# A change to a kernel

A Trainium2 kernel in raw Bass. Each change is traced through the code before it is run; then its result is given, and at the end why.

## The inputs

The reference program's inputs, by name, type and shape:

~~~text
dense_ctx: float32 [512, 16]
ids: int32 [512, 32]
tbl_0: float32 [12500, 16]
tbl_1: float32 [1000, 16]
tbl_2: float32 [12500, 16]
tbl_3: float32 [1250, 16]
tbl_4: float32 [1000, 16]
tbl_5: float32 [125000, 16]
tbl_6: float32 [1000, 16]
tbl_7: float32 [12500, 16]
tbl_8: float32 [125000, 16]
tbl_9: float32 [12500, 16]
tbl_10: float32 [1000, 16]
tbl_11: float32 [12500, 16]
tbl_12: float32 [1000, 16]
tbl_13: float32 [1250, 16]
tbl_14: float32 [1000, 16]
tbl_15: float32 [1250, 16]
tbl_16: float32 [1250, 16]
tbl_17: float32 [1250, 16]
tbl_18: float32 [1000, 16]
tbl_19: float32 [12500, 16]
tbl_20: float32 [125000, 16]
tbl_21: float32 [1000, 16]
tbl_22: float32 [1250, 16]
tbl_23: float32 [12500, 16]
tbl_24: float32 [12500, 16]
tbl_25: float32 [125000, 16]
tbl_26: float32 [125000, 16]
tbl_27: float32 [1000, 16]
tbl_28: float32 [125000, 16]
tbl_29: float32 [12500, 16]
tbl_30: float32 [12500, 16]
tbl_31: float32 [12500, 16]
W_top1: float32 [272, 512]
b_top1: float32 [512]
W_top2: float32 [512, 256]
b_top2: float32 [256]
W_top3: float32 [256, 1]
L0_rec_W0: float32 [128, 1024]
L0_rec_b0: float32 [128]
L0_rec_W1: float32 [128, 2048]
L0_rec_b1: float32 [128]
L0_rec_W2: float32 [128, 2048]
L0_rec_b2: float32 [128]
~~~

## The kernel

This version passes the check below. Lines that stand in the diff are not repeated here, as marked.

~~~python
from contextlib import ExitStack
import numpy as np
import concourse.bass as bass
from concourse import mybir
F32 = mybir.dt.float32
F32R = mybir.dt.float32r
I32 = mybir.dt.int32
ALU = mybir.AluOpType
ACT = mybir.ActivationFunctionType
AX = mybir.AxisListType
P = 128
B, F, E = 512, 32, 16
O = 128
G = O // 2
D = 16
N1, N2 = 512, 256
Q = P // F
C = 512
BC = C // E
JC = BC // Q
CHUNKS = B // BC
S0 = [0, 8, 1, 9]
T = F * G // P
T0 = 4
TD, QD = 4, 1
REPS = 3
# ... lines 27 to 52 stand in the diff
        def sb(name, shape, dt=F32):
            return ctx.enter_context(nc.sbuf_tensor(name, shape, dt))
        def ps(name):
            return ctx.enter_context(nc.psum_tensor(name, [P, 512], F32))
        def sem(name):
# ... lines 58 to 102 stand in the diff
        s_stage = sem("s_stage")
        s_whigh = sem("s_whigh")
        s_wlow = sem("s_wlow")
        s_cb = sem("s_cb")
# ... lines 107 to 118 stand in the diff
        s_m1 = sem("s_m1")
        s_hid1 = sem("s_hid1")
        s_m2 = sem("s_m2")
        s_hid2 = sem("s_hid2")
        s_hid2b = sem("s_hid2b")
        s_m3 = sem("s_m3")
# ... lines 125 to 138 stand in the diff
        def loads(i, k):
            return 16 * ((Q + 1) * (i + 1) - (k == 0))
        def still(c):
            v = scratch[c, 0:F, :]
            return bass.AP(v.tensor, v.offset, [[0, Q], [C, F], [1, C]])
        def windows(c, row, tiles):
            v = scratch[c, row:row + F, :]
            return bass.AP(v.tensor, v.offset, [[C, F], [2 * C, tiles], [1, C]])
        @block.sync
        def _(sp):
            sp.dma_start(ids_sb[:, :], ids).then_inc(s_ids, 16)
            sp.dma_start(base_sb[:, :], base).then_inc(s_ids, 16)
            sp.dma_start(w0_sb[:, :, :], w0a).then_inc(s_w0, 16)
            sp.dma_start(w0t_sb[:, :, :], w0b).then_inc(s_w0, 16)
# ... lines 153 to 159 stand in the diff
                    sp.dma_start(scratch[c, F * rep:F * rep + F, :].rearrange("r (q n) -> q r n", q=Q),
                                 emb[:, k, :, :].rearrange("p j e -> p (j e)")).then_inc(s_store, 16)
                sp.wait_ge(s_store, 16 * REPS * (c + 1))
            def load(c, k, t0, t1, done):
                for q in range(Q):
# ... lines 165 to 204 stand in the diff
                for j in range(JC):
                    nc.gpsimd.indirect_dma_start(
# ... lines 207 to 234 stand in the diff
            for part, tiles in ((slice(F, G), slice(0, 1)), (slice(G, P), slice(0, 1)), (slice(0, P), slice(1, T0))):
# ... lines 236 to 248 stand in the diff
                    if first:
                        dve.wait_ge(s_start[g], 16 * (Q if g else Q + 1))
                    if not first:
                        dve.wait_ge(s_used0, NG0 * (c - 1) + g + 1)
                    nc.vector.tensor_tensor(prod0[:, GT * g:GT * g + GT, :], x_rot[:, k, GT * g:GT * g + GT, :],
                                            twice(near), ALU.mult).then_inc(s_made0, 1)
                if not first:
# ... lines 256 to 276 stand in the diff
                nc.vector.tensor_reduce(feat[part, layer // 2, bass.ds(c * BC, BC)],
                                        kept[part, layer // 2, :].rearrange("p (b e) -> p b e", e=E),
                                        AX.X, ALU.add).then_inc(s_feat[layer], 1)
# ... lines 280 to 325 stand in the diff
                if not first:
                    act.wait_ge(s_feat[layer], c)
                relu(kept[KEEP[layer], layer // 2, :], layer, KEEP[layer]).then_inc(s_kept[layer], 1)
            def layer0(c, first):
# ... lines 330 to 383 stand in the diff
        @block.tensor
        def _(pe):
            def layer0(c, first):
                if not first:
                    pe.wait_ge(s_kept[0], c)
                for g in range(NG0 - 1):
                    pe.wait_ge(s_made0, NG0 * c + g + 1)
                    for t in range(GT * g, GT * g + GT):
                        mm = nc.tensor.matmul(y[0][:, :], w0_sb[:, t, :], prod0[:, t, :], start=t == 0, stop=False)
                    mm.then_inc(s_used0, 1)
# ... lines 394 to 425 stand in the diff
                    if n >= 2:
                        pe.wait_ge(s_hid1, n - 1)
                    cols, total = slice(P * n, P * n + P), m[n % 2][:, rows]
                    nc.tensor.matmul(total, top1_sb[:, 0, cols], feat[:, 0, rows], start=True, stop=False)
                    nc.tensor.matmul(total, top1_sb[:, 1, cols], feat[:, 1, rows], start=False, stop=False)
                    nc.tensor.matmul(total, top1d_sb[:, cols], dense_sb[:, rows],
                                     start=False, stop=True).then_inc(s_m1, 1)
            def mlp1_last():
# ... lines 434 to 439 stand in the diff
                    cols, total = slice(P * n, P * n + P), side[:, n, 0:LAST]
                    nc.tensor.matmul(total, top1_sb[:, 0, cols], feat[:, 0, rows], start=True, stop=False)
                    nc.tensor.matmul(total, top1d_sb[:, cols], dense_sb[:, rows], start=False, stop=False)
                pe.wait_ge(s_feat[2], CHUNKS)
                for n in range(N1 // P):
                    cols, total = slice(P * n, P * n + P), side[:, n, 0:LAST]
                    mm = nc.tensor.matmul(total, top1_sb[:, 1, cols], feat[:, 1, rows], start=False, stop=True)
                mm.then_inc(s_m1, 1)
            def mlp2(lot):
                a, b = LOTS[lot]
                for n in range(N2 // P):
# ... lines 451 to 488 stand in the diff
def kernel(**inputs):
    import concourse.bacc as bacc
    from concourse.bass_utils import run_bass_kernel_spmd
    a = {k: np.asarray(v) for k, v in inputs.items()}
    tables = [a[f"tbl_{f}"] for f in range(F)]
    first_row = np.cumsum([0] + [t.shape[0] for t in tables[:-1]]).astype(np.int32)
    p = np.arange(P)
    shift = np.array(S0)[p // F][:, None] + 2 * np.arange(T)[None, :]
    f12 = (shift + (p % F)[:, None]) % F
    pair12 = f12 * G + (p % G)[:, None]
    r0 = (p % F)[:, None] + 0 * f12[:, :T0]
    w0 = a["L0_rec_W0"].T
    w1 = np.roll(a["L0_rec_W1"], G, axis=0).T
    b1 = np.roll(a["L0_rec_b1"], G)
    w12 = np.stack([w1[pair12], a["L0_rec_W2"].T[pair12]], axis=1).reshape(P, 2, NG, GT, O)
    arrays = {
        "ids": a["ids"].reshape(CHUNKS, Q, JC, F).transpose(1, 3, 0, 2).reshape(P, B // Q),
        "base": np.repeat(np.tile(first_row, Q)[:, None], JC, axis=1),
        "tables": np.concatenate(tables, axis=0),
        "dense": np.concatenate([a["dense_ctx"].T, np.ones((1, B), np.float32)]),
# ... lines 509 to 516 stand in the diff
        "top2": a["W_top2"],
        "bias2": a["b_top2"].reshape(N2 // P, P).T,
        "top3": a["W_top3"].reshape(N2 // P, P).T,
    }
    nc = bacc.Bacc("TRN2", target_bir_lowering=False, num_devices=1)
    feeds, args = {}, []
    for name, v in arrays.items():
        v = np.ascontiguousarray(v)
        feeds[f"in_{name}"] = v
        args.append(nc.dram_tensor(f"in_{name}", v.shape, mybir.dt.from_np(v.dtype), kind="ExternalInput").ap())
    args.append(nc.dram_tensor("scratch", (CHUNKS, REPS * F, C), F32, kind="Internal").ap())
    args.append(nc.dram_tensor("out_y", (1, B), F32, kind="ExternalOutput").ap())
    dlrm_tower(nc, *args)
    r = run_bass_kernel_spmd(nc, [feeds], core_ids=[0])
    return r.results[0]["out_y"].reshape(B, 1)
~~~

## The check

Each version is built for the chip and then run in the instruction-level simulator with its race detector on. The run must end, and the outputs must be finite and agree with the reference within bounds. A version can fail by a data race, a semaphore race, a deadlock, NaN or inf, wrong values, a read of memory that it has not written, or a refusal by the build. The simulator fills memory that was never written with NaN and refuses most reads of bytes that still belong to an earlier tile.

## Change 1, to the kernel above

~~~diff
--- before.py
+++ after.py
@@ -27,26 +27,54 @@
 GT = 2
 NG = T // GT
 NG0 = T0 // GT + 1
-PLAIN = [g for g in range(NG) if g % 2 == 0]
-SPLIT = [g for g in range(NG) if g % 2 == 1]
-NP, NS = len(PLAIN), len(SPLIT)
-USE = [0, 2, 1, 4, 3, 6, 5, 7]
-PLAIN_RING = 4
-ROUGH_RING = 2
-PARTS_RING = 4
-assert sorted(USE) == sorted(PLAIN + SPLIT) == list(range(NG)) and NG - 1 in SPLIT and NG // 2 - 1 in SPLIT
-assert 2 * NP % PLAIN_RING == 2 * NS % ROUGH_RING == 2 * NS % PARTS_RING == 0
+KINDS = ["SPSDSSDP", "SPDSPSDS"]
+USE = [[1, 0, 2, 3, 4, 7, 5, 6], [1, 2, 0, 3, 4, 6, 5, 7]]
+ALL = [(layer, g) for layer in range(2) for g in range(NG)]
+OF = {kind: [x for x in ALL if KINDS[x[0]][x[1]] == kind] for kind in "PSD"}
+SPLIT = [x for x in ALL if x not in OF["P"]]
+RING = {"P": 2,
+        "rough S": 2,
+        "rough D": 1,
+        "parts S": 4,
+        "parts D": 1}
+assert all(sorted(order) == list(range(NG)) for order in USE)
+assert all(len(OF[buf[-1]]) % n == 0 for buf, n in RING.items())
+EARLY = 3
+SLOTS = 3
+STEPS = CHUNKS + 1
+LAST_STEP = STEPS - 1
+assert (STEPS - 5) % SLOTS == 0
 LOTS = [(0, (CHUNKS - 2) * BC), ((CHUNKS - 2) * BC, B)]
 LAST = LOTS[1][1] - LOTS[1][0]
+MLP_AFTER = CHUNKS - 3
+assert LOTS[0][1] == (MLP_AFTER + 1) * BC
+def kind_of(layer, g):
+    return KINDS[layer][g]
+def slot(buf, layer, g):
+    return OF[buf[-1]].index((layer, g)) % RING[buf]
+def last_user(buf, s, edge, layer, g):
+    same, ring = OF[buf[-1]], RING[buf]
+    n = same.index((layer, g))
+    while True:
+        n -= ring
+        back, (l, j) = -(n // len(same)), same[n % len(same)]
+        if edge is None or edge == LAST_STEP:
+            if not (edge and back == 0 and l == 0):
+                return s - back - l, l, j
+        elif edge - back < 0:
+            return None
+        elif edge - back - l >= 0:
+            return s - back - l, l, j
+def made(c, layer, g):
+    return NG * c + g + 1
 def used(c, layer, g):
-    return 2 * NG * c + NG * layer + USE.index(g) + 1
-def plain(c, layer, k):
-    return 2 * NP * c + NP * layer + k + 1
-def split(c, layer, k):
-    return 2 * NS * c + NS * layer + k + 1
-def before(groups, ring, layer, k):
-    n = len(groups) * layer + k - ring
-    return (0 if n >= 0 else 1, *divmod(n % (2 * len(groups)), len(groups)))
+    return NG * c + USE[layer].index(g) + 1
+def high_done(c, layer, g):
+    same = [j for l, j in SPLIT if l == layer]
+    return len(same) * c + same.index(g) + 1
+def low_done(c, layer, g):
+    same = [j for l, j in OF[kind_of(layer, g)] if l == layer]
+    return len(same) * c + same.index(g) + 1
 def dlrm_tower(nc, ids, base, tables, dense, w0a, w0b, w0d, w_plain, w_split, cin_bias,
                top1, top1d, top2, bias2, top3, scratch, out):
     with ExitStack() as ctx:
@@ -58,45 +86,52 @@
             return ctx.enter_context(nc.semaphore(name))
         ids_sb = sb("ids_sb", [P, B // Q], I32)
         base_sb = sb("base_sb", [P, JC], I32)
-        rows_sb = sb("rows_sb", [P, 2, JC], I32)
-        emb = sb("emb", [P, 2, JC, E])
-        x_still = sb("x_still", [P, 2, C])
-        x_rot = sb("x_rot", [P, 2, T, C])
+        rows_sb = sb("rows_sb", [P, SLOTS, JC], I32)
+        emb = sb("emb", [P, SLOTS, JC, E])
+        x_still = sb("x_still", [P, C])
+        x_rot = sb("x_rot", [P, SLOTS, T, C])
         prod0 = sb("prod0", [P, T0 + 1, C])
-        prod = sb("prod", [P, PLAIN_RING, GT, C])
-        rough = sb("rough", [P, ROUGH_RING, GT, C])
-        high = sb("high", [P, PARTS_RING, GT, C], F32R)
-        low = sb("low", [P, PARTS_RING, GT, C], F32R)
+        prod = sb("prod", [P, RING["P"], GT, C])
+        rough = sb("rough", [P, RING["rough S"], GT, C])
+        high = {kind: sb(f"high_{kind}", [P, RING[f"parts {kind}"], GT, C], F32R) for kind in "SD"}
+        low = {kind: sb(f"low_{kind}", [P, RING[f"parts {kind}"], GT, C], F32R) for kind in "SD"}
         w0_sb = sb("w0_sb", [P, T0, O])
-        w0t_sb = sb("w0t_sb", [P, T0, O])
         w0d_sb = sb("w0d_sb", [P, O])
-        wp_sb = sb("wp_sb", [P, 2, NP, GT, O])
-        w_high = sb("w_high", [P, 2, NS, GT, O], F32R)
-        w_low = sb("w_low", [P, 2, NS, GT, O], F32R)
-        w_stage = x_rot[:, 1, T - 2 * NS * GT * O // C:, :].rearrange("p t n -> p (t n)")
+        wp_sb = sb("wp_sb", [P, len(OF["P"]), GT, O])
+        w_high = sb("w_high", [P, len(SPLIT), GT, O], F32R)
+        w_low = sb("w_low", [P, len(SPLIT), GT, O], F32R)
         cb_sb = sb("cb_sb", [P, 3])
-        top1_sb = sb("top1_sb", [P, 2, N1])
-        top1d_sb = sb("top1d_sb", [D + 1, N1])
-        top2_sb = sb("top2_sb", [P, N1 // P, N2])
+        kept = sb("kept", [P, 2, C])
+        feat = sb("feat", [P, 2, B])
         top3_sb = sb("top3_sb", [P, N2 // P])
         b2_sb = sb("b2_sb", [P, N2 // P])
-        kept = sb("kept", [P, 2, C])
-        feat = sb("feat", [P, 2, B])
-        dense_sb = sb("dense_sb", [D + 1, B])
-        hid1 = sb("hid1", [P, N1 // P, LOTS[0][1]])
-        hid2 = sb("hid2", [P, N2 // P, LOTS[0][1]])
-        y_sb = sb("y_sb", [1, B])
+        before_x = x_rot[:, 2, T // 2:, :].rearrange("p t n -> p (t n)")
+        w0t_sb = before_x[:, 0:T0 * O].rearrange("p (t o) -> p t o", o=O)
+        w_stage = before_x[:, T0 * O:T0 * O + len(SPLIT) * GT * O]
+        after_x = x_rot[:, MLP_AFTER % SLOTS, :, :].rearrange("p t n -> p (t n)")
+        parts = {}
+        for name, size in (("top1", 2 * N1), ("top1d", N1), ("top2", N1 // P * N2), ("dense", B),
+                           ("hid1", N1 // P * LOTS[0][1]), ("hid2", N2 // P * LOTS[0][1]), ("y", B)):
+            parts[name], after_x = after_x[:, 0:size], after_x[:, size:]
+        top1_sb = parts["top1"].rearrange("p (k n) -> p k n", n=N1)
+        top1d_sb = parts["top1d"][0:D + 1, :]
+        top2_sb = parts["top2"].rearrange("p (k n) -> p k n", n=N2)
+        dense_sb = parts["dense"][0:D + 1, :]
+        hid1 = parts["hid1"].rearrange("p (n b) -> p n b", b=LOTS[0][1])
+        hid2 = parts["hid2"].rearrange("p (n b) -> p n b", b=LOTS[0][1])
+        y_sb = parts["y"][0:1, :]
         side = ctx.enter_context(nc.psum_tensor("side", [P, N1 // P, 512], F32))
         y = [side[:, 0, :], side[:, 1, :], ps("y2")]
-        h = [ps(f"h{k}") for k in range(2)]
-        x_near = ps("x_near")
-        m = [side[:, 2, :], side[:, 3, :], y[0]]
+        x_near = side[:, 2, :]
+        h = [side[:, 3, :], ps("h1")]
+        rough_d = ctx.enter_context(nc.psum_tensor("rough_d", [P, GT, C], F32))
+        m = [x_near, y[0]]
         s_ids = sem("s_ids")
         s_rows = sem("s_rows")
-        s_gather = [sem("s_gather0"), sem("s_gather1")]
+        s_gather = [sem(f"s_gather{k}") for k in range(SLOTS)]
         s_store = sem("s_store")
         s_start = [sem("s_start0"), sem("s_start1")]
-        s_x = [[sem(f"s_x{a}{b}") for b in range(2)] for a in range(2)]
+        s_x = [[sem(f"s_x{a}{b}") for b in range(2)] for a in range(SLOTS)]
         s_w0 = sem("s_w0")
         s_w0ready = sem("s_w0ready")
         s_wp = sem("s_wp")
@@ -107,12 +142,11 @@
         s_top = sem("s_top")
         s_made0 = sem("s_made0")
         s_used0 = sem("s_used0")
-        s_plain = sem("s_plain")
-        s_rough = sem("s_rough")
-        s_high = sem("s_high")
-        s_low = sem("s_low")
+        s_made = [sem("s_made1"), sem("s_made2")]
+        s_high = [sem("s_high1"), sem("s_high2")]
+        s_low = {kind: [sem(f"s_low{kind}{n}") for n in (1, 2)] for kind in "SD"}
+        s_used = [sem("s_used1"), sem("s_used2")]
         s_near = sem("s_near")
-        s_used = sem("s_used")
         s_h = [sem("s_h0"), sem("s_h1")]
         s_kept = [sem(f"s_kept{k}") for k in range(3)]
         s_feat = [sem(f"s_feat{k}") for k in range(3)]
@@ -125,14 +159,14 @@
         s_ysb = sem("s_ysb")
         s_out = sem("s_out")
         block = ctx.enter_context(nc.Block())
-        def over_chunks(eng, step):
-            step(0, 0, 0, True, None)
-            step(1, 0, 1, False, None)
-            with eng.Fori(1, CHUNKS // 2 - 1) as i:
-                step(i * 2, i, 0, False, None)
-                step(i * 2 + 1, i, 1, False, None)
-            step(CHUNKS - 2, CHUNKS // 2 - 1, 0, False, 0)
-            step(CHUNKS - 1, CHUNKS // 2 - 1, 1, False, 1)
+        def over_steps(eng, step):
+            for s in range(2):
+                step(s, 0, s, s)
+            with eng.Fori(0, (STEPS - 5) // SLOTS) as j:
+                for s in range(2, 2 + SLOTS):
+                    step(j * SLOTS + s, j + s // SLOTS, s % SLOTS, None)
+            for s in range(STEPS - 3, STEPS):
+                step(s, s // SLOTS, s % SLOTS, s)
         KEEP = [slice(0, G), slice(G, P), slice(0, P)]
         HAND = [slice(G, P), slice(0, G)]
         SHIFT16 = slice(F * QD, F * QD + F)
@@ -153,7 +187,7 @@
             sp.dma_start(w0d_sb[SHIFT16, :], w0d).then_inc(s_w0, 16)
             sp.dma_start(cb_sb[:, :], cin_bias).then_inc(s_cb, 16)
             sp.dma_start(w_stage, w_split).then_inc(s_stage, 16)
-            sp.dma_start(wp_sb[:, :, :, :, :], w_plain).then_inc(s_wp, 16)
+            sp.dma_start(wp_sb[:, :, :, :], w_plain).then_inc(s_wp, 16)
             def store(c, i, k):
                 sp.wait_ge(s_gather[k], 16 * JC * (i + 1))
                 for rep in range(REPS):
@@ -165,40 +199,50 @@
                     sp.dma_start(x_rot[F * q:F * q + F, k, t0:t1, :],
                                  windows(c, S0[q] + 2 * t0, t1 - t0)).then_inc(done, 16)
             def fetch(c, i, k, half, prior):
+                if half == 0:
+                    sp.dma_start(x_still[:, :], still(c)).then_inc(s_x[k][0], 16)
                 if prior:
-                    sp.wait_ge(s_rough, split(c - 2, 1, (half + 1) * NS // 2 - 1))
-                if half == 0:
-                    sp.dma_start(x_still[:, k, :], still(c)).then_inc(s_x[k][0], 16)
+                    sp.wait_ge(s_made[1], made(c - SLOTS, 1, (half + 1) * NG // 2 - 1))
                 load(c, k, half * T // 2, (half + 1) * T // 2, s_x[k][half])
             store(0, 0, 0)
-            sp.dma_start(x_still[:, 0, :], still(0)).then_inc(s_start[0], 16)
+            sp.dma_start(x_still[:, :], still(0)).then_inc(s_start[0], 16)
             load(0, 0, 0, GT, s_start[0])
             load(0, 0, GT, T0 + 1, s_start[1])
             load(0, 0, T0 + 1, T // 2, s_x[0][0])
             fetch(0, 0, 0, 1, False)
             store(1, 0, 1)
+            sp.wait_ge(s_made0, NG0)
             fetch(1, 0, 1, 0, False)
+            fetch(1, 0, 1, 1, False)
+            store(2, 0, 2)
+            sp.wait_ge(s_near, 1)
+            fetch(2, 0, 2, 0, False)
             sp.wait_ge(s_wlow, 1)
-            fetch(1, 0, 1, 1, False)
-            for dst, src in ((top1_sb[:, :, :], top1.rearrange("(k p) n -> p k n", p=P)),
-                             (top1d_sb[:, :], top1d),
-                             (top2_sb[:, :, :], top2.rearrange("(k p) n -> p k n", p=P)),
-                             (top3_sb[:, :], top3), (b2_sb[:, :], bias2),
-                             (dense_sb[:, :], dense)):
+            fetch(2, 0, 2, 1, False)
+            with sp.Fori(1, CHUNKS // SLOTS) as i:
+                for k in range(SLOTS):
+                    sp.wait_ge(s_near, i * SLOTS + k - 1)
+                    store(i * SLOTS + k, i, k)
+                    fetch(i * SLOTS + k, i, k, 0, True)
+                    fetch(i * SLOTS + k, i, k, 1, True)
+            for c in range(CHUNKS // SLOTS * SLOTS, CHUNKS):
+                sp.wait_ge(s_near, c - 1)
+                store(c, c // SLOTS, c % SLOTS)
+                fetch(c, c // SLOTS, c % SLOTS, 0, True)
+                fetch(c, c // SLOTS, c % SLOTS, 1, True)
+            sp.wait_ge(s_made[1], NG * (MLP_AFTER + 1))
+            for dst, src in ((top1_sb, top1.rearrange("(k p) n -> p k n", p=P)), (top1d_sb, top1d),
+                             (top2_sb, top2.rearrange("(k p) n -> p k n", p=P)),
+                             (top3_sb[:, :], top3), (b2_sb[:, :], bias2), (dense_sb, dense)):
                 sp.dma_start(dst, src).then_inc(s_top, 16)
-            with sp.Fori(1, CHUNKS // 2) as i:
-                for k in range(2):
-                    store(i * 2 + k, i, k)
-                    fetch(i * 2 + k, i, k, 0, True)
-                    fetch(i * 2 + k, i, k, 1, True)
             sp.wait_ge(s_ysb, len(LOTS))
-            sp.dma_start(out, y_sb[:, :]).then_inc(s_out, 16)
+            sp.dma_start(out, y_sb).then_inc(s_out, 16)
             sp.wait_ge(s_out, 16)
         @block.gpsimd
         def _(pool):
             def number_rows(c, k, prior):
                 if prior:
-                    pool.wait_ge(s_store, 16 * REPS * (c - 1))
+                    pool.wait_ge(s_store, 16 * REPS * (c - SLOTS + 1))
                 nc.gpsimd.tensor_tensor(rows_sb[:, k, :], ids_sb[:, bass.ds(c * JC, JC)], base_sb[:, :],
                                         ALU.add).then_inc(s_rows, 1)
             def look_up(k):
@@ -207,28 +251,33 @@
                         out=emb[:, k, j, :], out_offset=None, in_=tables,
                         in_offset=bass.IndirectOffsetOnAxis(ap=rows_sb[:, k, j:j + 1], axis=0),
                     ).then_inc(s_gather[k], 16)
-            def take_low(c, layer, n):
-                at = (NS * layer + n) % PARTS_RING
-                pool.wait_ge(s_high, split(c, layer, n))
-                nc.gpsimd.tensor_tensor(low[:, at, :, :], rough[:, (NS * layer + n) % ROUGH_RING, :, :],
-                                        high[:, at, :, :].bitcast(F32), ALU.subtract).then_inc(s_low, 1)
-            def step(c, i, k, first, lot):
-                if lot is None:
-                    number_rows(c + 2, k, True)
-                for n in range(NS):
-                    if lot is None and n == NS - 1:
-                        pool.wait_ge(s_rows, c + 3)
-                    take_low(c, 0, n)
-                if lot is None:
-                    look_up(k)
-                for n in range(NS):
-                    take_low(c, 1, n)
+            def take_low(c, layer, g):
+                at = slot("parts S", layer, g)
+                pool.wait_ge(s_high[layer], high_done(c, layer, g))
+                nc.gpsimd.tensor_tensor(low["S"][:, at, :, :], rough[:, slot("rough S", layer, g), :, :],
+                                        high["S"][:, at, :, :].bitcast(F32), ALU.subtract).then_inc(s_low["S"][layer], 1)
+            def step(s, i, k, edge):
+                ahead = edge is None or s + 2 < CHUNKS
+                k2 = (k + 2) % SLOTS
+                if ahead:
+                    number_rows(s + 2, k2, edge is None or s + 2 >= SLOTS)
+                if edge != LAST_STEP:
+                    s_groups = [g for l, g in OF["S"] if l == 0]
+                    for g in s_groups:
+                        if ahead and g == s_groups[-1]:
+                            pool.wait_ge(s_rows, s + 3)
+                        take_low(s, 0, g)
+                if ahead:
+                    look_up(k2)
+                if edge != 0:
+                    for g in [g for l, g in OF["S"] if l == 1]:
+                        take_low(s - 1, 1, g)
             pool.wait_ge(s_ids, 32)
             for c in range(2):
                 number_rows(c, c, False)
                 pool.wait_ge(s_rows, c + 1)
                 look_up(c)
-            over_chunks(pool, step)
+            over_steps(pool, step)
         @block.vector
         def _(dve):
             dve.wait_ge(s_w0, 48)
@@ -236,13 +285,13 @@
                 nc.vector.tensor_tensor(w0_sb[part, tiles, :], w0_sb[part, tiles, :], w0t_sb[part, tiles, :],
                                         ALU.add).then_inc(s_w0ready, 1)
             dve.wait_ge(s_whigh, 1)
-            nc.vector.tensor_tensor(w_low[:, :, :, :, :].rearrange("p l k t o -> p (l k t o)"), w_stage,
-                                    w_high[:, :, :, :, :].rearrange("p l k t o -> p (l k t o)").bitcast(F32),
+            nc.vector.tensor_tensor(w_low[:, :, :, :].rearrange("p k t o -> p (k t o)"), w_stage,
+                                    w_high[:, :, :, :].rearrange("p k t o -> p (k t o)").bitcast(F32),
                                     ALU.subtract).then_inc(s_wlow, 1)
             def twice(v):
                 return v.rearrange("p (a n) -> p a n", a=1).to_broadcast([P, GT, C])
-            def layer0(c, i, k, first):
-                near = x_still[:, 0, :] if first else x_near[:, :]
+            def layer0(c, k, first):
+                near = x_still[:, :] if first else x_near[:, :]
                 if not first:
                     dve.wait_ge(s_near, c)
                 for g in range(NG0 - 1):
@@ -256,21 +305,22 @@
                     dve.wait_ge(s_used0, NG0 * c)
                 nc.vector.tensor_tensor(prod0[SHIFT16, T0, :], x_rot[SHIFT16, k, TD, :], near[SHIFT16, :],
                                         ALU.mult).then_inc(s_made0, 1)
-            def make(c, k, layer, g, first):
-                if g in PLAIN:
-                    n = PLAIN.index(g)
-                    back, l, j = before(PLAIN, PLAIN_RING, layer, n)
-                    dst, done = prod[:, (NP * layer + n) % PLAIN_RING, :, :], s_plain
-                    if not (first and back):
-                        dve.wait_ge(s_used, used(c - back, l, PLAIN[j]))
-                else:
-                    n = SPLIT.index(g)
-                    back, l, j = before(SPLIT, ROUGH_RING, layer, n)
-                    dst, done = rough[:, (NS * layer + n) % ROUGH_RING, :, :], s_rough
-                    if not (first and back):
-                        dve.wait_ge(s_low, split(c - back, l, j))
-                nc.vector.tensor_tensor(dst, x_rot[:, k, GT * g:GT * g + GT, :],
-                                        twice(h[layer][:, :]), ALU.mult).then_inc(done, 1)
+            def make(s, k, edge, layer, g):
+                kind = kind_of(layer, g)
+                buf = {"P": "P", "S": "rough S", "D": "rough D"}[kind]
+                dst = {"P": prod, "S": rough}[kind][:, slot(buf, layer, g), :, :] if kind != "D" else rough_d[:, :, :]
+                last = last_user(buf, s, edge, layer, g)
+                if last and kind == "P":
+                    dve.wait_ge(s_used[last[1]], used(*last))
+                elif last:
+                    dve.wait_ge(s_low[kind][last[1]], low_done(*last))
+                nc.vector.tensor_tensor(dst, x_rot[:, (k - layer) % SLOTS, GT * g:GT * g + GT, :],
+                                        twice(h[layer][:, :]), ALU.mult).then_inc(s_made[layer], 1)
+            def take_low(c, layer, g):
+                at = slot("parts D", layer, g)
+                dve.wait_ge(s_high[layer], high_done(c, layer, g))
+                nc.vector.tensor_tensor(low["D"][:, at, :, :], rough_d[:, :, :],
+                                        high["D"][:, at, :, :].bitcast(F32), ALU.subtract).then_inc(s_low["D"][layer], 1)
             def sum_lanes(c, layer):
                 part = KEEP[layer]
                 dve.wait_ge(s_kept[layer], c + 1)
@@ -280,46 +330,59 @@
             def scores(lot):
                 a, b = LOTS[lot]
                 dve.wait_ge(s_m3, lot + 1)
-                nc.vector.tensor_copy(y_sb[:, a:b], m[2 - 2 * lot][0:1, 0:b - a]).then_inc(s_ysb, 1)
-            def step(c, i, k, first, lot):
-                dve.wait_ge(s_h[0], 2 * (c + 1))
-                if first:
-                    dve.wait_ge(s_x[0][0], loads(0, 0))
+                nc.vector.tensor_copy(y_sb[:, a:b], m[0][0:1, 0:b - a]).then_inc(s_ysb, 1)
+            def step(s, i, k, edge):
+                if edge != LAST_STEP:
+                    dve.wait_ge(s_h[0], 2 * (s + 1))
+                    if edge == 0:
+                        dve.wait_ge(s_x[0][0], loads(0, 0))
+                    for g in range(NG):
+                        if g == NG // 2:
+                            dve.wait_ge(s_x[k][1], 16 * Q * (i + 1))
+                        make(s, k, edge, 0, g)
+                        if g and kind_of(0, g - 1) == "D":
+                            take_low(s, 0, g - 1)
+                        if g == SUM2_AFTER and edge not in (0, 1):
+                            sum_lanes(s - 2, 2)
+                        if g == SUM0_AFTER:
+                            sum_lanes(s, 0)
+                if edge is None or s + 1 < CHUNKS:
+                    layer0(s + 1, (k + 1) % SLOTS, False)
+                if edge == 0:
+                    sum_lanes(0, 1)
+                    return
+                dve.wait_ge(s_h[1], 2 * s)
                 for g in range(NG):
-                    if g == NG // 2:
-                        dve.wait_ge(s_x[k][1], 16 * Q * (i + 1))
-                    make(c, k, 0, g, first)
-                    if g == NG // 2 and not first:
-                        sum_lanes(c - 1, 2)
-                    if g == NG // 2 + 1:
-                        sum_lanes(c, 0)
-                if lot != 1:
-                    layer0(c + 1, i + k, 1 - k, False)
-                dve.wait_ge(s_h[1], 2 * (c + 1))
-                for g in range(NG):
-                    make(c, k, 1, g, first)
-                    if g == NG // 2:
-                        sum_lanes(c, 1)
-                if lot == 1:
+                    make(s, k, edge, 1, g)
+                    if g and kind_of(1, g - 1) == "D":
+                        take_low(s - 1, 1, g - 1)
+                    if g == SUM1_AFTER:
+                        if edge != LAST_STEP:
+                            sum_lanes(s, 1)
+                        else:
+                            sum_lanes(s - 2, 2)
+                if edge == LAST_STEP:
                     scores(0)
-                    sum_lanes(c, 2)
-            layer0(0, 0, 0, True)
-            over_chunks(dve, step)
+                    sum_lanes(s - 1, 2)
+            SUM2_AFTER, SUM0_AFTER, SUM1_AFTER = 6, 3, 2
+            assert KINDS[0][-1] != "D" and KINDS[1][-1] != "D"
+            layer0(0, 0, True)
+            over_steps(dve, step)
             dve.wait_ge(s_m2, 2 * (N2 // P))
-            nc.vector.tensor_scalar(hid2[:, 1, 0:LAST], m[2][:, 0:LAST], b2_sb[:, 1:2], 0.0,
+            nc.vector.tensor_scalar(hid2[:, 1, 0:LAST], m[1][:, 0:LAST], b2_sb[:, 1:2], 0.0,
                                     ALU.add, ALU.max).then_inc(s_hid2b, 1)
             scores(1)
         @block.scalar
         def _(act):
             act.wait_ge(s_stage, 16)
-            nc.scalar.activation(w_high[:, :, :, :, :].rearrange("p l k t o -> p (l k t o)"), w_stage,
+            nc.scalar.activation(w_high[:, :, :, :].rearrange("p k t o -> p (k t o)"), w_stage,
                                  ACT.Copy).then_inc(s_whigh, 1)
             act.wait_ge(s_cb, 16)
             def relu(dst, layer, part):
                 return nc.scalar.activation(dst, y[layer][part, :], ACT.Relu, bias=cb_sb[part, layer:layer + 1])
             def hand_on(c, layer, first):
                 if not first:
-                    act.wait_ge(s_rough, split(c - 1, layer, NS - 1))
+                    act.wait_ge(s_made[layer], NG * c)
                 relu(h[layer][0:G, :], layer, HAND[layer]).then_inc(s_h[layer], 1)
                 relu(h[layer][G:P, :], layer, HAND[layer]).then_inc(s_h[layer], 1)
             def keep(c, layer, first):
@@ -330,54 +393,67 @@
                 act.wait_ge(s_used0, NG0 * (c + 1))
                 hand_on(c, 0, first)
                 keep(c, 0, first)
-            def round_high(c, layer, n, first):
-                back, l, j = before(SPLIT, PARTS_RING, layer, n)
-                if not (first and back):
-                    act.wait_ge(s_used, used(c - back, l, SPLIT[j]))
-                act.wait_ge(s_rough, split(c, layer, n))
-                nc.scalar.activation(high[:, (NS * layer + n) % PARTS_RING, :, :],
-                                     rough[:, (NS * layer + n) % ROUGH_RING, :, :], ACT.Copy).then_inc(s_high, 1)
-            def bring_near(c, i, k, first):
+            def round_high(s, edge, layer, g):
+                kind = kind_of(layer, g)
+                last = last_user(f"parts {kind}", s, edge, layer, g)
+                if last:
+                    act.wait_ge(s_used[last[1]], used(*last))
+                act.wait_ge(s_made[layer], made(s - layer, layer, g))
+                src = rough[:, slot("rough S", layer, g), :, :] if kind == "S" else rough_d[:, :, :]
+                nc.scalar.activation(high[kind][:, slot(f"parts {kind}", layer, g), :, :], src,
+                                     ACT.Copy).then_inc(s_high[layer], 1)
+            def bring_near(c, i, k):
                 act.wait_ge(s_x[k][0], loads(i, k))
-                if not first:
-                    act.wait_ge(s_made0, NG0 * c)
-                nc.scalar.activation(x_near[:, :], x_still[:, k, :], ACT.Copy).then_inc(s_near, 1)
+                act.wait_ge(s_made0, NG0 * c)
+                nc.scalar.activation(x_near[:, :], x_still[:, :], ACT.Copy).then_inc(s_near, 1)
             def hidden1(n):
                 act.wait_ge(s_m1, n + 1)
                 nc.scalar.activation(hid1[:, n, :], m[n % 2][:, 0:LOTS[0][1]], ACT.Relu).then_inc(s_hid1, 1)
             def hidden2(lot, n):
                 a, b = LOTS[lot]
                 act.wait_ge(s_m2, N2 // P * lot + n + 1)
-                nc.scalar.activation(hid2[:, n, 0:b - a], m[n + lot][:, 0:b - a], ACT.Relu,
+                nc.scalar.activation(hid2[:, n, 0:b - a], m[n][:, 0:b - a], ACT.Relu,
                                      bias=b2_sb[:, n:n + 1]).then_inc(s_hid2, 1)
-            def step(c, i, k, first, lot):
-                if first:
-                    round_high(c, 0, 0, first)
-                for n in range(1, NS):
-                    round_high(c, 0, n, first)
-                    if lot == 1 and n < 3:
-                        hidden2(0, n - 1)
-                if lot != 1:
-                    bring_near(c + 1, i + k, 1 - k, first)
-                act.wait_ge(s_used, 2 * NG * c + NG)
-                hand_on(c, 1, first)
-                keep(c, 1, first)
-                round_high(c, 1, 0, first)
-                if lot != 1:
-                    layer0(c + 1, False)
-                if lot == 0:
+            def step(s, i, k, edge):
+                split1 = [g for l, g in SPLIT if l == 0]
+                split2 = [g for l, g in SPLIT if l == 1]
+                if edge != LAST_STEP:
+                    for n, g in enumerate(split1[EARLY if edge not in (0, 1) else 0:]):
+                        round_high(s, edge, 0, g)
+                        if n == NEAR_AFTER and (edge is None or s + 1 < CHUNKS):
+                            bring_near(s + 1, i + (k + 1) // SLOTS, (k + 1) % SLOTS)
+                if edge == 0:
+                    act.wait_ge(s_used[0], NG)
+                    hand_on(0, 1, True)
+                    keep(0, 1, True)
+                    layer0(1, False)
+                    return
+                if edge != LAST_STEP:
+                    act.wait_ge(s_used[0], NG * (s + 1))
+                    keep(s, 1, False)
+                if edge == LAST_STEP - 1:
                     act.wait_ge(s_top, 16 * 6)
                     hidden1(0)
-                for n in range(1, NS):
-                    round_high(c, 1, n, first)
-                    if lot == 0:
-                        hidden1(n)
-                if lot != 1:
-                    round_high(c + 1, 0, 0, False)
-                act.wait_ge(s_used, 2 * NG * (c + 1))
-                keep(c, 2, first)
+                    hidden1(1)
+                for n, g in enumerate(split2):
+                    if n == LAYER0_AFTER and (edge is None or s + 1 < CHUNKS):
+                        layer0(s + 1, False)
+                    round_high(s, edge, 1, g)
+                    if edge == LAST_STEP - 1 and n < 2:
+                        hidden1(n + 2)
+                    if edge == LAST_STEP and n < N2 // P:
+                        hidden2(0, n)
+                if edge != LAST_STEP:
+                    hand_on(s, 1, False)
+                    if edge != LAST_STEP - 1:
+                        for g in split1[:EARLY]:
+                            round_high(s + 1, None if edge is None else edge + 1, 0, g)
+                act.wait_ge(s_used[1], NG * s)
+                keep(s - 1, 2, edge == 1)
+            NEAR_AFTER = 2
+            LAYER0_AFTER = 3
             layer0(0, True)
-            over_chunks(act, step)
+            over_steps(act, step)
             act.wait_ge(s_m1, N1 // P + 1)
             nc.scalar.activation(hid1[:, :, 0:LAST], side[:, :, 0:LAST], ACT.Relu).then_inc(s_hid1, 1)
             hidden2(1, 0)
@@ -394,32 +470,37 @@
                 pe.wait_ge(s_made0, NG0 * (c + 1))
                 nc.tensor.matmul(y[0][:, :], w0d_sb[SHIFT16, :], prod0[SHIFT16, T0, :],
                                  start=False, stop=True).then_inc(s_used0, 1)
-            def layer(c, l, first):
-                total = y[l + 1][:, :]
-                if not first:
+            def layer(s, l, edge, between=None):
+                total, c = y[l + 1][:, :], s - l
+                if edge != l:
                     pe.wait_ge(s_kept[l + 1], c)
-                for g in USE:
-                    start, stop = g == USE[0], g == USE[-1]
-                    if g in PLAIN:
-                        n = PLAIN.index(g)
-                        pe.wait_ge(s_plain, plain(c, l, n))
+                    if l == 0:
+                        pe.wait_ge(s_h[1], 2 * c)
+                for n, g in enumerate(USE[l]):
+                    if between and n == NG // 2:
+                        between()
+                    start, stop = n == 0, n == NG - 1
+                    kind = kind_of(l, g)
+                    if kind == "P":
+                        pe.wait_ge(s_made[l], made(c, l, g))
                         for t in range(GT):
-                            mm = nc.tensor.matmul(total, wp_sb[:, l, n, t, :],
-                                                  prod[:, (NP * l + n) % PLAIN_RING, t, :],
+                            mm = nc.tensor.matmul(total, wp_sb[:, OF["P"].index((l, g)), t, :],
+                                                  prod[:, slot("P", l, g), t, :],
                                                   start=start and t == 0, stop=stop and t == GT - 1)
                     else:
-                        n = SPLIT.index(g)
-                        at = (NS * l + n) % PARTS_RING
-                        pe.wait_ge(s_low, split(c, l, n))
+                        k, at = SPLIT.index((l, g)), slot(f"parts {kind}", l, g)
+                        pe.wait_ge(s_low[kind][l], low_done(c, l, g))
                         for t in range(GT):
-                            hi, lo = w_high[:, l, n, t, :], w_low[:, l, n, t, :]
-                            nc.tensor.matmul(total, hi, high[:, at, t, :], start=start and t == 0, stop=False)
-                            nc.tensor.matmul(total, hi, low[:, at, t, :], start=False, stop=False)
-                            mm = nc.tensor.matmul(total, lo, high[:, at, t, :], start=False,
-                                                  stop=stop and t == GT - 1)
-                    mm.then_inc(s_used, 1)
+                            w_hi, w_lo = w_high[:, k, t, :], w_low[:, k, t, :]
+                            hi, lo = high[kind][:, at, t, :], low[kind][:, at, t, :]
+                            nc.tensor.matmul(total, w_hi, hi, start=start and t == 0, stop=False)
+                            nc.tensor.matmul(total, w_hi, lo, start=False, stop=False)
+                            mm = nc.tensor.matmul(total, w_lo, hi, start=False, stop=stop and t == GT - 1)
+                    mm.then_inc(s_used[l], 1)
             def mlp1_first():
                 rows = slice(*LOTS[0])
+                pe.wait_ge(s_made0, NG0 * CHUNKS)
+                pe.wait_ge(s_kept[0], CHUNKS)
                 for k in range(3):
                     pe.wait_ge(s_feat[k], LOTS[0][1] // BC)
                 for n in range(N1 // P):
@@ -434,6 +515,7 @@
                 rows = slice(*LOTS[1])
                 pe.wait_ge(s_hid2, N2 // P)
                 pe.wait_ge(s_ysb, 1)
+                pe.wait_ge(s_made[0], NG * CHUNKS)
                 for k in range(2):
                     pe.wait_ge(s_feat[k], CHUNKS)
                 for n in range(N1 // P):
@@ -451,38 +533,37 @@
                     for k in range(N1 // P):
                         if n == 0 or not lot:
                             pe.wait_ge(s_hid1, N1 // P + 1 if lot else k + 1 if n else N1 // P)
-                        mm = nc.tensor.matmul(m[n + lot][:, 0:b - a], top2_sb[:, k, P * n:P * n + P],
+                        mm = nc.tensor.matmul(m[n][:, 0:b - a], top2_sb[:, k, P * n:P * n + P],
                                               hid1[:, k, 0:b - a], start=k == 0, stop=k == N1 // P - 1)
                     mm.then_inc(s_m2, 1)
             def mlp3(lot):
                 a, b = LOTS[lot]
-                if not lot:
-                    pe.wait_ge(s_kept[0], CHUNKS)
+                pe.wait_ge(s_hid2, N2 // P + lot)
+                if lot:
+                    pe.wait_ge(s_hid2b, 1)
                 for k in range(N2 // P):
-                    if lot and k:
-                        pe.wait_ge(s_hid2b, 1)
-                    else:
-                        pe.wait_ge(s_hid2, N2 // P * lot + k + 1)
-                    mm = nc.tensor.matmul(m[2 - 2 * lot][0:1, 0:b - a], top3_sb[:, k:k + 1], hid2[:, k, 0:b - a],
+                    mm = nc.tensor.matmul(m[0][0:1, 0:b - a], top3_sb[:, k:k + 1], hid2[:, k, 0:b - a],
                                           start=k == 0, stop=k == N2 // P - 1)
                 mm.then_inc(s_m3, 1)
-            def step(c, i, k, first, lot):
-                if lot == 1:
-                    mlp2(0)
-                layer(c, 0, first)
-                if lot != 1:
-                    layer0(c + 1, False)
-                if lot == 0:
+            def step(s, i, k, edge):
+                if edge != LAST_STEP:
+                    layer(s, 0, edge)
+                if edge is None or s + 1 < CHUNKS:
+                    layer0(s + 1, False)
+                if edge == LAST_STEP - 1:
                     pe.wait_ge(s_top, 16 * 6)
                     mlp1_first()
-                if lot == 1:
-                    mlp3(0)
-                layer(c, 1, first)
+                if edge == LAST_STEP:
+                    mlp2(0)
+                if edge != 0:
+                    layer(s, 1, edge, between=mlp3_first if edge == LAST_STEP else None)
+            def mlp3_first():
+                mlp3(0)
             pe.wait_ge(s_w0ready, 3)
             layer0(0, True)
             pe.wait_ge(s_wp, 16)
             pe.wait_ge(s_wlow, 1)
-            over_chunks(pe, step)
+            over_steps(pe, step)
             mlp1_last()
             mlp2(1)
             mlp3(1)
@@ -509,8 +590,8 @@
         "w0a": w0[r0 * F + f12[:, :T0]],
         "w0b": w0[f12[:, :T0] * F + r0],
         "w0d": w0[np.arange(F) * F + (np.arange(F) + F // 2) % F],
-        "w_plain": w12[:, :, PLAIN],
-        "w_split": w12[:, :, SPLIT].reshape(P, 2 * NS * GT * O),
+        "w_plain": np.stack([w12[:, layer, g] for layer, g in OF["P"]], axis=1),
+        "w_split": np.stack([w12[:, layer, g] for layer, g in SPLIT], axis=1).reshape(P, -1),
         "cin_bias": np.stack([a["L0_rec_b0"], b1, a["L0_rec_b2"]], axis=1),
         "top1": a["W_top1"][:2 * P],
         "top1d": np.concatenate([a["W_top1"][2 * P:], a["b_top1"][None]]),
~~~

### Trace

1. Hunks in order.
 - Constants: KINDS, OF, RING, SLOTS=3, STEPS=17, `last_user` and count helpers replace PLAIN/SPLIT.
 - Buffers: three-slot `x_rot`, `emb`, `rows_sb`; single `x_still`; `high`/`low` per kind; w0t and w_stage alias slot 2; MLP tensors alias slot 13%3=1. PSUM: `h[0]`=side bank 3, `x_near`=side bank 2, new two-bank `rough_d`, `m`=[x_near, y0].
 - Semaphores: `s_made`, `s_high`, `s_low`, `s_used` become per layer (`s_low` also per kind).
 - `over_steps`: step s runs layer 0 of chunk s and layer 1 of chunk s-1.
 - SP, Pool, DVE, ACT and PE bodies follow; the host packs w_plain and w_split by the new lists.

2. Constants. CHUNKS=16, T=16, NG=8, NG0=3. P = (0,1),(0,7),(1,1),(1,4). S = (0,0),(0,2),(0,4),(0,5),(1,0),(1,3),(1,5),(1,7). D = (0,3),(0,6),(1,2),(1,6). Lengths 4, 8, 4 divide by every ring. (17-5)%3=0, and 448=14*32. The steps run 0,1, then 2..13 over four trips, then 14..16; i=s//3 and k=s%3 hold in each.

3. Does SBUF fit? In bytes per partition: ids, base, rows, emb 2176; x_still 2048; x_rot 98304; prod0 10240; prod and rough 16384; high and low 40960; w0 and w0d 2560; wp 4096; w_high and w_low 24576; kept and feat 8192; cb, top3, b2 28. The sum is 209564. The Trainium skill's SBUF page gives about 208 KiB usable, 212992 bytes. About 3.3 KiB remains, more than padding three tiny tensors takes. PSUM: 4+1+1+2 = 8 banks, exactly full.

4. Aliases. `before_x` holds 4096 floats and 512+3072=3584 are used. Chunk 2's second half overwrites it after `sp.wait_ge(s_wlow, 1)`; w_low is made on DVE after the w0t additions and after `s_whigh`, so all readers are past. `after_x` holds 8192 and 1024+512+1024+512+1792+896+512=6272 are used. SP writes there after `s_made[1]` reaches 112, the last layer-1 make of chunk 13; the next chunk in slot 1 would be 16, which does not exist.

5. Input slots. Chunk c overwrites c-3. Half 0 waits 8(c-3)+4, half 1 waits 8(c-3)+8 on `s_made[1]`; the layer-1 makes are the last DVE reads of those halves. Can the single `x_still` be overwritten early? Chunk 1 waits `s_made0`>=3; chunk c waits `s_near`>=c-1, the count after `bring_near(c-1)`. No. `loads` gives 64 for chunk 0 and 80 for chunk 1, matching the increments. Chunk c+3's early still load cannot fill chunk c's count: `s_near`>=c+2 lies after `bring_near(c)` met it.

6. Pool. `number_rows(s+2)` waits 48*(s) on `s_store`, so chunk s-1, the former owner of that slot, is stored and its gathers are over. Chunk 2 has a fresh slot. `s_rows`>=s+3 precedes `look_up`. Step 13 fetches chunk 15; 14 does not look ahead.

7. `last_user`. Steady (0,0) in "parts S": index -4 gives back 1, (1,0), chunk s-2. At edge 1 that chunk is -1, so the loop goes on to (0,0) of chunk 0. At step 16, (1,2) in "rough D" skips (0,6) and (0,3), absent there, and returns (14,1,6). In "P", (1,1) returns (14,1,1). Each is the true previous tenant.

8. Does `rough_d` meet a bank conflict? DVE writes in `make`; ACT waits `s_made` before reading; DVE's `take_low` waits `s_high`; the next D make waits `s_low["D"]`. All accesses are serialized. `take_low` has one PSUM input and one SBUF input, legal by the PSUM page; the output to PSUM is fp32. `low` reuse follows through `s_high`, whose writer waited `s_used` of the slot.

9. Can DVE's own wait hang? Layer 0: after make(3) and make(4) it waits high(3). Make(4)'s ring wait needs only low of (0,0), which follows high(0). ACT rounds 0,2,3 at the end of the previous step, before `s_used[1]`. High(6) needs used (s,0,3), fourth in PE's order [1,0,2,3,...], whose operands precede it. `sum_lanes(s-2, 2)` after make(6) needs keep(s-2,2), issued after high(3) only. At step 0 ACT rounds 0,2,3 before `bring_near(1)`, whose load was fetched already. It closes.

10. Layer 1. DVE's `sum_lanes(s, 1)` after g=2 waits keep(s,1), which ACT issues after `s_used[0]`>=8(s+1), needing layer-0 work alone. ACT reaches `layer0(s+1)` after highs 0,2,3; DVE's layer0(s+1) precedes layer-1 makes. High(6) needs used (s-1,1,2), second in PE's order. `hand_on(s, 1)` waits `s_made[1]`>=8s, all makes of chunk s-1. No cycle arises.

11. Accumulators. PE reuses y1 after `s_kept[1]`>=c and the added `s_h[1]`>=2c, covering both ACT reads, which matter because keep now precedes hand_on. y2 waits `s_kept[2]`. For y0 the keep follows the hand-on. h[0] is rewritten after `s_made[0]`>=8c and h[1] after `s_made[1]`>=8c.

12. Tail. `mlp1_first` writes x_near and y0 after `s_made0`>=48 and `s_kept[0]`>=16. Its `s_feat[2]`>=14 comes from step 15, g=6. ACT interleaves hidden1(0),(1), then (2),(3) between rounds 0 and 2; PE needs `s_hid1` 1 and 2, so both advance. `mlp2(0)` starts at `s_hid1`>=4. `mlp3(0)` sits after four groups, 1,2,0,3; hidden2(0,1) comes after round 2 and before round 3, which group 3 needs, so it is reachable.

13. `mlp1_last` writes all side banks. Bank 3 (h[0]) is freed by `s_made[0]`>=128, bank 1 by `s_feat[1]` and the layer-1 makes that needed hand_on, bank 2 by `s_ysb`>=1, bank 0 by `s_hid2`>=2. `s_hid2` then totals 3, as `N2 // P + lot` asks. `mlp2(1)` waits `s_hid1`>=5, so the side read is over.

14. Host. `w_split` stacks twelve [2,128] blocks in SPLIT order, and PE indexes `SPLIT.index((l, g))`; `w_plain` follows OF["P"] likewise. Moving groups between plain and split keeps the same products, so values stay within the earlier accuracy.

15. No step leaves an open fault. The riskiest new access is `rough_d`, a single PSUM buffer shared by ACT and DVE, closed by `dve.wait_ge(s_high[layer], high_done(c, layer, g))` and the `s_low["D"]` wait in `make`. Next come the aliases in `x_rot`, closed by `sp.wait_ge(s_wlow, 1)` and `sp.wait_ge(s_made[1], NG * (MLP_AFTER + 1))`. The residual risk is the narrow SBUF margin and the tightly interleaved engine orders. The forecast is a pass.

Verdict before the run: it passes the check (chance of passing: 86 in 100).

### Result

The version passed the check.

## Why change 1 passed

A near version failed with a data race:

~~~text
PsumBankConflict: PSUM bank conflict (core 0): PE WRITE(side) and the earlier Activation READ(side) both use PSUM bank 1, partitions 0-31, and nothing orders them: the earlier instruction is Activation instruction #36 and engine PE is only synchronized with Activation instructions through #34.
Prior Instruction I-1486 : ACT Activation out=[dt.float32@h1_set+32768:[[512, 64], [1, 512]]] in=[dt.float32@side_set+512:[[2048, 64], [1, 512]], dt.float32@cb_sb_set+1:[[3, 64], [1, 1]], 1, 0] func=ActivationFunctionType.Relu  update:S[s_h1]++1
[cut]
~~~

From that version to this one:

~~~diff
--- before.py
+++ after.py
@@ -201,6 +201,4 @@
             def fetch(c, i, k, half, prior):
                 if half == 0:
-                    if prior:
-                        sp.wait_ge(s_near, c - 1)
                     sp.dma_start(x_still[:, :], still(c)).then_inc(s_x[k][0], 16)
                 if prior:
@@ -224,8 +222,10 @@
             with sp.Fori(1, CHUNKS // SLOTS) as i:
                 for k in range(SLOTS):
+                    sp.wait_ge(s_near, i * SLOTS + k - 1)
                     store(i * SLOTS + k, i, k)
                     fetch(i * SLOTS + k, i, k, 0, True)
                     fetch(i * SLOTS + k, i, k, 1, True)
             for c in range(CHUNKS // SLOTS * SLOTS, CHUNKS):
+                sp.wait_ge(s_near, c - 1)
                 store(c, c // SLOTS, c % SLOTS)
                 fetch(c, c // SLOTS, c % SLOTS, 0, True)
@@ -475,4 +475,6 @@
                 if edge != l:
                     pe.wait_ge(s_kept[l + 1], c)
+                    if l == 0:
+                        pe.wait_ge(s_h[1], 2 * c)
                 for n, g in enumerate(USE[l]):
                     if between and n == NG // 2:
~~~

The easiest place to break is y[1], bank 1 of `side`. From step 1 on, ACT issues `keep(s, 1, False)`, then the layer-1 rounds, and only later `hand_on(s, 1, False)`, whose two relus also read y[1]. So `pe.wait_ge(s_kept[l + 1], c)` no longer covers the last readers. In the starting kernel `hand_on(c, 1, first)` stood before `keep(c, 1, first)`, and the `s_kept` wait came after both.

The new line is `pe.wait_ge(s_h[1], 2 * c)`. Each `hand_on` increments `s_h[1]` twice, so 2c means that chunks 0 to c-1 are handed on before PE starts layer 0 of chunk c.

The near version lacks that line. Its message names the ACT read of `side_set+512`, 64 partitions, into `h1_set+32768` (64*512) with `S[s_h1]++1`: the second relu of `hand_on` for layer 1. PE knew ACT only through #34, and the read is #36. The PE write is not numbered; likely it is the first matmul of `layer(s, 0, edge)`. The rule, that two engines on one bank and quadrant must be ordered, comes from the message and the PSUM page.

The other difference moves the `s_near` wait from `fetch` to before `store`; it still precedes the `x_still` load and does not bear on this bank.

On a chip. No chip run of this version is shown, and a pass in the simulator leaves that open.

The trace in hindsight. The forecast was right. Step 11 decided it: it names the `s_h[1]` wait and says it matters because keep now precedes hand_on. Step 15 ranked `rough_d` as riskiest, and the near run shows y[1] was the place that broke.

Step 12 is false in "(2),(3) between rounds 0 and 2": the call stands after `round_high`, so `hidden1(2)` follows round 0 and `hidden1(3)` follows round 2, before round 3. Its conclusion survives.

Step 10 is false in "needing layer-0 work alone": PE's layer 0 also waits `s_h[1]`, whose `hand_on` waits for earlier layer-1 makes, and `keep` waits `s_feat[1]`. These belong to earlier chunks, so no cycle follows.

Step 14 is false in "keeps the same products": a split group sums three F32R products of rounded parts and leaves out `w_low` times `low`, and four more groups are now split. The pass, not that reason, settles the values.

Step 8 is loose in "the output to PSUM is fp32": `take_low` writes `low["D"]` in SBUF, and it is `make` that writes `rough_d`, which is fp32.

The pass settles the narrow SBUF margin and, in the simulator, the interleaved orders.

To carry over. When a change reorders two readers of one PSUM bank on an engine, check that the writer's wait still counts the reader that now comes last; here moving `keep` ahead of `hand_on` left the `s_kept` wait short, and the wait on `s_h[1]` closes it.
